# A change to a kernel

A Trainium2 kernel in raw Bass. Each change is traced through the code before it is run; then its result is given, and at the end why.

## The inputs

From the reference program:

~~~python
kernel_name = 'mk_gnn_resnorm_d2_gnn_r16_531f1e'
_drawn_inputs = setup_inputs
def setup_inputs(seed: int=0):
    np.random.seed(seed)
    _w = jnp.asarray
    def _rec_inputs():
        import jax
        import jax.numpy as jnp
        _gk = jax.random.key(seed)
        x = -0.000202 + 1 * jax.random.normal(jax.random.fold_in(_gk, 1), (6250, 64), jnp.float32)
        src = jax.random.randint(jax.random.fold_in(_gk, 2), (200000,), 0, 6250, jnp.int32)
        dst = jax.random.randint(jax.random.fold_in(_gk, 3), (200000,), 0, 6250, jnp.int32)
        _o = jnp.argsort(dst, stable=True)
        src = src[_o]
        dst = dst[_o]
        edge_attr3_2x64 = jax.random.uniform(jax.random.fold_in(_gk, 12), (200000, 2, 64), jnp.float32, 0.0, 1)
        return (x, src, dst, edge_attr3_2x64)
    x, src, dst, edge_attr3_2x64 = _rec_inputs()
    def _L0_gnn_setup():
        import jax, jax.numpy as jnp
        import numpy as np
        BETA = 0.2
        GAMMA = 0.95
        N_NODES = 6250
        N_EDGES = 100000
        D = 64
        key = jax.random.key(seed)
        k1, k2, k3, k4 = jax.random.split(key, 4)
        z = jax.random.normal(k1, (N_NODES, D), dtype=jnp.float32)
        e = jax.random.uniform(k2, (N_EDGES, 2, D), dtype=jnp.float32)
        src = jax.random.randint(k3, (N_EDGES,), 0, N_NODES, dtype=jnp.int64)
        dst = jax.random.randint(k4, (N_EDGES,), 0, N_NODES, dtype=jnp.int64)
        return {'z': z, 'e': e, 'src': src, 'dst': dst}
    _L0_gnn_all = _L0_gnn_setup()
    _L0_gnn_in = {k: v for k, v in _L0_gnn_all.items() if k in ()}
    del _L0_gnn_all
    def _L1_gnn_setup():
        import jax, jax.numpy as jnp
        import numpy as np
        N_NODES = 3125
        N_EDGES = 25000
        FEAT = 64
        HEADS = 4
        key = jax.random.key(seed)
        k = jax.random.split(key, 7)
        x = jax.random.normal(k[0], (N_NODES, FEAT), dtype=jnp.float32)
        edge_index = jax.random.randint(k[1], (2, N_EDGES), 0, N_NODES, dtype=jnp.int32)
        s = 1.0 / np.sqrt(FEAT)
        Wq = jax.random.normal(k[2], (HEADS, FEAT, FEAT), dtype=jnp.float32) * s
        Wk = jax.random.normal(k[3], (HEADS, FEAT, FEAT), dtype=jnp.float32) * s
        Wv = jax.random.normal(k[4], (HEADS, FEAT, FEAT), dtype=jnp.float32) * s
        Wout = jax.random.normal(k[5], (FEAT, FEAT), dtype=jnp.float32) * s
        return {'x': x, 'Wq': Wq, 'Wk': Wk, 'Wv': Wv, 'Wout': Wout, 'edge_index': edge_index}
    _L1_gnn_all = _L1_gnn_setup()
    _L1_gnn_in = {k: v for k, v in _L1_gnn_all.items() if k in ('Wq', 'Wk', 'Wv', 'Wout')}
    del _L1_gnn_all
    return {'x': x, 'src': src, 'dst': dst, 'edge_attr3_2x64': edge_attr3_2x64, 'L1_gnn_Wq': _L1_gnn_in['Wq'], 'L1_gnn_Wk': _L1_gnn_in['Wk'], 'L1_gnn_Wv': _L1_gnn_in['Wv'], 'L1_gnn_Wout': _L1_gnn_in['Wout']}
def setup_inputs(seed=0):
    import zlib
    import numpy as np
    out = dict(_drawn_inputs(seed))
    spreads = {}
    factors = {}
    for name, (base, spread) in spreads.items():
        noise = np.random.default_rng([zlib.crc32(name.encode()), seed]).standard_normal(out[name].shape)
        drawn = base * np.exp(spread * noise) if base else spread * noise
        out[name] = jnp.asarray(drawn.astype(out[name].dtype))
    for name, factor in factors.items():
        out[name] = (out[name] * factor).astype(out[name].dtype)
    return out
~~~

## The kernel

This version passes the check below. Parts that the changes do not touch are left out, as marked.

~~~python
from contextlib import ExitStack
import numpy as np
import concourse.bass as bass
from concourse import mybir
ALU = mybir.AluOpType
ACT = mybir.ActivationFunctionType
F32 = mybir.dt.float32
I32 = mybir.dt.int32
AX_X = mybir.AxisListType.X
P = 128
CPP = 4
CH = P * CPP
BETA, GAMMA = 0.2, 0.95
MASKED = -1.0e30
NO_MAX = 1.0e25
FMAX = 3.4028234663852886e38
def gnn_resnorm_kernel(nc, x, src, dst, edge, Wq, Wk, Wv, Wout, out):
    N, D = x.shape
    E = src.shape[0]
    H = Wq.shape[0]
    NB = -(-N // P)
    NPAD = NB * P
    GN = P // H // 2
    NG = NPAD // GN
    NW = NG // 2
    WPB = P // (2 * GN)
    HP = P // 2
    D2 = 2 * D
    EW = D2 + 1
    FULL = E // CH
    TAIL = (E - FULL * CH) // CPP
    S1 = 6
    S2 = 8
    SB = 4
    NC = -(-(FULL + 1) // S2) * S2
    EPAD = NC * CH
    TP_ = NC // CPP
    assert FULL % S1 == 0 and TAIL > 0 and (E - FULL * CH) % CPP == 0 and NC % CPP == 0
    UG = -(-NB // 4)
    LAST = N - (NB - 1) * P
    ctx = ExitStack()
    with ctx:
        def sb(name, shape, dt=F32):
            return ctx.enter_context(nc.sbuf_tensor(name, shape, dt))
        def pb(name):
            return ctx.enter_context(nc.psum_tensor(name, [P, 512], F32))
        def sem(name):
            return ctx.enter_context(nc.semaphore(name))
        src_pad = nc.dram_tensor("src_pad", [EPAD], I32, kind="Internal").ap()
        dst_pad = nc.dram_tensor("dst_pad", [EPAD], I32, kind="Internal").ap()
        zmax_dram = nc.dram_tensor("zmax_dram", [NPAD, 1], F32, kind="Internal").ap()
        x1_dram = nc.dram_tensor("x1_dram", [NPAD, D], F32, kind="Internal").ap()
        visits_dram = nc.dram_tensor("visits_dram", [3, NC], I32, kind="Internal").ap()
# ... lines 54 to 59 left out
        U = big[0:D, :]
# ... lines 61 to 71 left out
        ident = sb("ident", [P, P])
        lohi = sb("lohi", [TP_, 4 * CPP])
        lohi_i = sb("lohi_i", [TP_, 12 * CPP], I32)
        visits = sb("visits", [1, 3 * NC], I32)
        pads = sb("pads", [1, 2 * (EPAD - E)], I32)
        wv = sb("wv", [D, H, D])
        wo = sb("wo", [D, D])
        A = sb("A", [D, H, D])
# ... lines 80 to 84 left out
        O = sb("O", [P, (NW + 1) * D])
        l_st = sb("l_st", [P, NW + 1])
        nm_st = sb("nm_st", [P, NW + 1])
        XS = sb("XS", [P, S2 * CPP * D])
        idx2 = [sb(f"idx2_{k}", [P, CPP], I32) for k in range(S2)]
        dst_b = [sb(f"dst_b{k}", [96, CH], I32) for k in range(SB)]
        XT = [sb(f"XT{k}", [96, CH]) for k in range(2)]
        wq, wk, wqT, wkT = (XT[k][0:D, a:a + H * D].rearrange("f (h d) -> f h d", h=H) for k in range(2) for a in (0, H * D))
        Ubuf = sb("Ubuf", [96, P])
        win_ids = sb("win_ids", [96, NG])
        row_j = sb("row_j", [96, 2])
        Pm = sb("Pm", [P, CH])
        PT = sb("PT", [P, CH])
        rmax = sb("rmax", [P, 1])
        cur = sb("cur", [P, 1])
        nm_old = sb("nm_old", [P, 1])
        alpha = sb("alpha", [P, 2])
        rsum = sb("rsum", [P, 2])
        OT = PT[0:D, :]
        aggT = Pm[0:D, 0:P]
        eqm = Pm[0:D, P:2 * P].bitcast(mybir.dt.uint32)
        psA, psS, psT, psV, psX, psM, psN = (pb(n) for n in ("psA", "psS", "psT", "psV", "psX", "psM", "psN"))
# ... lines 107 to 109 left out
        s_const, s_init, dch, s_act = (sem(n) for n in ("constants", "initialised", "vector_chain", "act_stage"))
# ... lines 111 to 113 left out
        head1, q_done, hot_a, hot_b, used_a, used_b, added = (
            sem(n) for n in ("head1", "q_done", "hot_a", "hot_b", "used_a", "used_b", "added"))
# ... lines 116 to 118 left out
        gather_steps, turn_steps = sem("gather_steps"), sem("turn_steps")
        ld2 = [sem(f"dst2_loaded{k}") for k in range(SB)]
        lx2 = [sem(f"idx2_loaded{k}") for k in range(S2)]
        xg = [sem(f"x1_gathered{k}") for k in range(S2)]
        (head2, tx_done, xt_done, s_done, mask_done, u_done, tp_done, pt_done, pv_done, upd, max_done, dst_conv,
         cur_done, exp_done, al_done, nm_kept, nm_taken) = (
            sem(n) for n in ("head2", "tx_done", "xt_done", "s_done", "mask_done", "u_done", "tp_done", "pt_done",
                             "pv_done", "upd", "max_done", "dst_converted", "cur_done", "exp_done", "al_done", "nm_kept", "nm_taken"))
        s_on, s_ot, s_otc, s_ag, s_agc, s_y, s_yc, s_fin, s_out = (
# ... lines 128 to 133 left out
        dst_rows = dst_pad.rearrange("(s e) -> s e", e=CH)
        def xs(slot, c):
            return XS[:, (slot * CPP + c) * D:(slot * CPP + c + 1) * D]
# ... lines 137 to 139 left out
        def _(sp):
            RW = 16
# ... lines 142 to 162 left out
            def load1(c, k):
                sp.wait_ge(head1, c + 3)
                if isinstance(c, int):
                    sp.dma_start(e_sb[k][0:TAIL, :, 0:D2], tail_v).then_inc(ld1[k], 16)
                    sp.dma_start(dst_i[k][:, :], dst_v[c]).then_inc(ld1[k], 16)
                    sp.dma_start(idx1[k][:, :], src_v[c]).then_inc(lx1[k], 16)
                else:
                    sp.dma_start(e_sb[k][:, :, 0:D2], edge_v[bass.ds(c, 1)].rearrange("s p c d -> (s p) c d")).then_inc(ld1[k], 16)
                    sp.dma_start(dst_i[k][:, :], dst_v[bass.ds(c, 1)].rearrange("s p c -> (s p) c")).then_inc(ld1[k], 16)
                    sp.dma_start(idx1[k][:, :], src_v[bass.ds(c, 1)].rearrange("s p c -> (s p) c")).then_inc(lx1[k], 16)
# ... lines 173 to 185 left out
            sp.wait_ge(s_fin, 1)
# ... lines 187 to 190 left out
        def _(pool):
# ... lines 192 to 207 left out
            pool.memset(Ubuf[:, :], MASKED).then_inc(s_const, 1)
            pool.wait_ge(s_const, 6)
            mask_w = Ubuf[D:96, :].rearrange("j (g h n) -> j g h n", g=2, h=H)
            pool.affine_select(out=mask_w, in_=mask_w, compare_op=ALU.is_equal, fill=0.0, base=0,
                               pattern=[[-GN, 2], [0, H], [-1, GN]], channel_multiplier=1).then_inc(s_const, 1)
            pool.wait_ge(s_const, 7)
            def gather1(c, k, i):
                pool.wait_ge(head1, c + 3)
                pool.wait_ge(lx1[k], i * 16 + 16)
                pool.sem_inc(gather_steps, 1)
                for j in range(CPP):
                    pool.indirect_dma_start(zm[k][:, j:j + 1], None, zmax_dram,
                                            bass.IndirectOffsetOnAxis(ap=idx1[k][:, j:j + 1], axis=0)).then_inc(zg[k], 16)
# ... lines 221 to 239 left out
        def _(dve):
            links = [0]
            def link(ins):
                links[0] += 1
                ins.then_inc(dch, 1)
                dve.wait_ge(dch, links[0])
# ... lines 246 to 255 left out
            dve.memset(cur[:, :], NO_MAX)
# ... lines 257 to 259 left out
            for s in (used_a, used_b, added, s_done, pt_done, pv_done, upd, exp_done, al_done):
# ... lines 261 to 279 left out
            def col(k):
                return lohi_i[:, k * c4:(k + 1) * c4]
# ... lines 282 to 286 left out
            link(dve.tensor_scalar(col(8), col(3), 256.0, None, ALU.mult))
            link(dve.tensor_tensor(col(10), col(8), col(11), ALU.add))
# ... lines 289 to 307 left out
            def add_before(wpv, vv):
                dve.wait_ge(used_b, vv)
                dve.wait_ge(added, vv)
                o = acc[:, bass.ds(wpv * EW, EW)]
                dve.tensor_tensor(o, o, psA[:, 0:EW], ALU.add).then_inc(added, 1)
# ... lines 313 to 358 left out
            def layer_norm(o, n_act):
                s = stat[:, 0:NB]
                m = stat[:, NB:2 * NB]
                link(dve.tensor_reduce(s, x1v[:, :, :], AX_X, ALU.add))
                link(dve.tensor_scalar(m, s, 1.0 / D, None, ALU.mult))
                link(dve.tensor_tensor(x1v[:, :, :], x1v[:, :, :], m.unsqueeze(2).broadcast_to([P, NB, D]), ALU.subtract))
                link(dve.tensor_tensor(tmp[:, :], x1[:, :], x1[:, :], ALU.mult))
                link(dve.tensor_reduce(s, tmpv[:, :, :], AX_X, ALU.add))
                link(dve.tensor_scalar(m, s, 1.0 / D, 1e-5, ALU.mult, ALU.add))
                dve.sem_inc(s_act, 1)
                dve.wait_ge(s_act, n_act)
                link(dve.reciprocal(s, stat[:, 2 * NB:3 * NB]))
                return dve.tensor_tensor(o, x1v[:, :, :], s.unsqueeze(2).broadcast_to([P, NB, D]), ALU.mult)
            layer_norm(x1v[:, :, :], 2).then_inc(s_x1, 1)
            par = dve.alloc_register("parity")
            dve.reg_mov(v, 1)
            dve.reg_mov(wp, 0)
            dve.reg_mov(par, 0)
            def copy_probs(vv):
                dve.wait_ge(tp_done, vv)
                dve.wait_ge(pv_done, vv)
                dve.tensor_copy(PT[:, :], psT[:, :]).then_inc(pt_done, 1)
            HALVES = (slice(0, HP), slice(HP, P))
            def update(cols, pv_, vv):
                dve.wait_ge(pv_done, vv + 1)
                dve.wait_ge(al_done, vv)
                dve.wait_ge(upd, vv)
                for half, cw in zip(HALVES, cols):
                    al = alpha[half, bass.ds(pv_, 1)]
                    ls = l_st[half, bass.ds(cw, 1)]
                    dve.scalar_tensor_tensor(out=ls, in0=ls, scalar=al, in1=rsum[half, bass.ds(pv_, 1)],
                                             op0=ALU.mult, op1=ALU.add)
                for half, cw in zip(HALVES, cols):
                    al = alpha[half, bass.ds(pv_, 1)]
                    o = O[half, bass.ds(cw * D, D)]
                    last = dve.scalar_tensor_tensor(out=o, in0=o, scalar=al, in1=psV[half, 0:D],
                                                    op0=ALU.mult, op1=ALU.add)
                last.then_inc(upd, 1)
            c0 = dve.alloc_register("column_even")
            c1 = dve.alloc_register("column_odd")
            p0 = dve.alloc_register("column_even_before")
            p1 = dve.alloc_register("column_odd_before")
            dve.reg_mov(p0, 0)
            dve.reg_mov(p1, 0)
            with dve.Fori(0, NC // S2) as i:
                for k in range(S2):
                    c = i * S2 + k
                    code = dve.value_load(visits[0:1, bass.ds(c + NC, 1)], min_val=1, max_val=256 * NG)
                    dve.sem_inc(head2, 1)
                    dve.wait_ge(ld2[k % SB], i * (16 * S2 // SB) + 16 * (k // SB + 1))
                    dve.reg_alu(w, code, 8, ALU.logical_shift_right)
                    dve.reg_alu(hi, code, 255, ALU.bitwise_and)
                    with dve.Fori(0, dve.snap(hi, min_val=1, max_val=NW)):
                        dve.reg_alu(c1, w, 1, ALU.logical_shift_right)
                        dve.reg_add(c0, w, 1)
                        dve.reg_alu(c0, c0, 1, ALU.logical_shift_right)
                        wv = dve.snap(w, min_val=0, max_val=NG - 1)
                        now = (dve.snap(c0, min_val=0, max_val=NW), dve.snap(c1, min_val=0, max_val=NW))
                        prev = (dve.snap(p0, min_val=0, max_val=NW), dve.snap(p1, min_val=0, max_val=NW))
                        vv = dve.snap(v, min_val=1)
                        pr = dve.snap(par, min_val=0, max_val=1)
                        dve.wait_ge(s_done, vv)
                        dve.tensor_scalar(XT[k % 2][D:96, :].rearrange("j (c p) -> j c p", c=CPP),
                                          dst_b[k % SB][D:96, :].rearrange("j (p c) -> j c p", c=CPP),
                                          win_ids[D:96, bass.ds(wv, 1)], None, ALU.not_equal).then_inc(mask_done, 1)
                        dve.wait_ge(al_done, vv)
                        for half, cw in zip(HALVES, prev):
                            last = dve.tensor_copy(nm_st[half, bass.ds(cw, 1)], cur[half, :])
                        last.then_inc(nm_kept, 1)
                        copy_probs(vv)
                        dve.wait_ge(nm_kept, vv)
                        for half, cw in zip(HALVES, now):
                            last = dve.tensor_copy(nm_old[half, :], nm_st[half, bass.ds(cw, 1)])
                        last.then_inc(nm_taken, 1)
                        dve.wait_ge(s_done, vv + 1)
                        dve.tensor_reduce(rmax[:, :], psS[:, :], AX_X, ALU.max).then_inc(max_done, 1)
                        dve.wait_ge(max_done, vv)
                        dve.wait_ge(nm_taken, vv)
                        dve.scalar_tensor_tensor(out=cur[:, :], in0=rmax[:, :], scalar=-1.0,
                                                 in1=nm_old[:, :], op0=ALU.mult,
                                                 op1=ALU.min).then_inc(cur_done, 1)
                        update(prev, 1 - pr, vv)
                        dve.reg_mov(p0, c0)
                        dve.reg_mov(p1, c1)
                        dve.reg_add(w, w, 2)
                        dve.reg_add(v, v, 1)
                        dve.reg_alu(par, par, 1, ALU.bitwise_xor)
            vv = dve.snap(v, min_val=1)
            copy_probs(vv)
            update((dve.snap(p0, min_val=0, max_val=NW), dve.snap(p1, min_val=0, max_val=NW)),
                   1 - dve.snap(par, min_val=0, max_val=1), vv)
# ... lines 450 to 471 left out
        def _(act):
# ... lines 473 to 492 left out
            v = act.alloc_register("visit")
            w = act.alloc_register("window")
            n = act.alloc_register("windows")
            c0 = act.alloc_register("column_even")
            c1 = act.alloc_register("column_odd")
            par = act.alloc_register("parity")
            act.reg_mov(v, 1)
            act.reg_mov(par, 0)
            act.wait_ge(s_uc, 2 * UG)
            act.wait_ge(tx_done, 1)
            act.copy(XT[0][0:D, :], psX[0:D, :]).then_inc(xt_done, 1)
            with act.Fori(0, NC // S2) as i:
                for k in range(S2):
                    c = i * S2 + k
                    code = act.value_load(visits[0:1, bass.ds(c + NC, 1)], min_val=1, max_val=256 * NG)
                    act.reg_alu(w, code, 8, ALU.logical_shift_right)
                    act.reg_alu(n, code, 255, ALU.bitwise_and)
                    act.wait_ge(tx_done, c + 2)
                    act.wait_ge(s_done, act.snap(v, min_val=1))
                    act.copy(XT[(k + 1) % 2][0:D, :], psX[0:D, :]).then_inc(xt_done, 1)
                    with act.Fori(0, act.snap(n, min_val=1, max_val=NW)):
                        act.reg_add(c0, w, 1)
                        act.reg_alu(c0, c0, 1, ALU.logical_shift_right)
                        act.reg_alu(c1, w, 1, ALU.logical_shift_right)
                        even = act.snap(c0, min_val=0, max_val=NW)
                        odd = act.snap(c1, min_val=0, max_val=NW)
                        vv = act.snap(v, min_val=1)
                        pr = act.snap(par, min_val=0, max_val=1)
                        act.wait_ge(s_done, vv)
                        act.copy(Ubuf[0:D, 0:HP], U[:, bass.ds(even * P, HP)])
                        act.copy(Ubuf[0:D, HP:P], U[:, bass.ds(odd * P + HP, HP)]).then_inc(u_done, 1)
                        act.wait_ge(cur_done, vv)
                        act.wait_ge(tp_done, vv)
                        act.wait_ge(upd, vv)
                        act.activation(Pm[:, :], psS[:, :], ACT.Exp, bias=cur[:, :],
                                       accum_out=rsum[:, bass.ds(pr, 1)]).then_inc(exp_done, 1)
                        act.activation(alpha[:, bass.ds(pr, 1)], nm_old[:, :], ACT.Exp,
                                       bias=cur[:, :], scale=-1.0).then_inc(al_done, 1)
                        act.reg_add(w, w, 2)
                        act.reg_add(v, v, 1)
                        act.reg_alu(par, par, 1, ALU.bitwise_xor)
# ... lines 534 to 542 left out
        def _(pe):
# ... lines 544 to 593 left out
            before = pe.alloc_register("slot_before")
            pe.reg_mov(v, 1)
            pe.reg_mov(before, 0)
            def turn_rows(k):
                for j in range(CPP):
                    last = pe.transpose(psX[0:D, j * P:(j + 1) * P], xs(k, j), ident[:, :])
                last.then_inc(tx_done, 1)
            def turn_probs(vv):
                pe.wait_ge(exp_done, vv)
                pe.wait_ge(pt_done, vv)
                for j in range(CPP):
                    last = pe.transpose(psT[:, j * P:(j + 1) * P], Pm[:, j * P:(j + 1) * P], ident[:, :])
                last.then_inc(tp_done, 1)
            def weigh(vv, off):
                pe.wait_ge(pt_done, vv + 1)
                pe.wait_ge(upd, vv)
                for j in range(CPP):
                    last = pe.matmul(psV[:, 0:D], PT[:, j * P:(j + 1) * P], XS[:, bass.ds(off + j * D, D)],
                                     start=(j == 0), stop=(j == CPP - 1))
                last.then_inc(pv_done, 1)
            pe.wait_ge(xg[0], 16 * CPP)
            turn_rows(0)
            with pe.Fori(0, NC // S2) as i:
                for k in range(S2):
                    c = i * S2 + k
                    count = pe.value_load(visits[0:1, bass.ds(c + 2 * NC, 1)], min_val=1, max_val=NW)
                    pe.wait_ge(xt_done, c + 1)
                    pe.wait_ge(xg[(k + 1) % S2], i * (16 * CPP) + (16 * CPP) * (2 if k == S2 - 1 else 1))
                    pe.sem_inc(turn_steps, 1)
                    turn_rows((k + 1) % S2)
                    with pe.Fori(0, count):
                        vv = pe.snap(v, min_val=1)
                        turn_probs(vv)
                        pe.wait_ge(mask_done, vv)
                        pe.wait_ge(u_done, vv)
                        pe.matmul(psS[:, :], Ubuf[:, :], XT[k % 2][:, :], start=True, stop=True).then_inc(s_done, 1)
                        weigh(vv, pe.snap(before, min_val=0, max_val=(S2 - 1) * CPP * D))
                        pe.reg_mov(before, k * CPP * D)
                        pe.reg_add(v, v, 1)
            vv = pe.snap(v, min_val=1)
            turn_probs(vv)
            weigh(vv, pe.snap(before, min_val=0, max_val=(S2 - 1) * CPP * D))
# ... lines 636 to 653 left out
_INS = ["x", "src", "dst", "edge_attr3_2x64", "L1_gnn_Wq", "L1_gnn_Wk", "L1_gnn_Wv", "L1_gnn_Wout"]
def kernel(**inputs):
# ... lines 656 to 659 left out
    for name in _INS:
        a = np.ascontiguousarray(inputs[name])
        arrays[f"in_{name}"] = a
        args.append(nc.dram_tensor(f"in_{name}", a.shape, mybir.dt.from_np(a.dtype), kind="ExternalInput").ap())
    out = nc.dram_tensor("out", inputs["x"].shape, F32, kind="ExternalOutput").ap()
# ... lines 665 to 668 left out
~~~

## The check

Each version is built for the chip and then run in the instruction-level simulator with its race detector on. The run must end, and the outputs must be finite and agree with the reference within bounds. A version can fail by a data race, a semaphore race, a deadlock, NaN or inf, wrong values, a read of memory that it has not written, or a refusal by the build. The simulator fills memory that was never written with NaN and refuses most reads of bytes that still belong to an earlier tile. The race detector takes semaphore waits and drains, with what follows from them, as order. Queue order serves between TensorE's matmuls and transposes, except in the row-tile case below; on another engine it does not order a compute instruction's write after an earlier compute instruction's read, whatever the distance. It also counts as data races, when nothing orders them, two engines on one PSUM bank and 32-partition quadrant, reads included; two matmuls from different row tiles of one tiling mode into one bank and quadrant; and two Pool instructions in which different Q7 cores both read or both write the same 16 partitions, the cores being counted from each operand's start partition. A wait on an engine's compute instruction covers its earlier compute instructions. Most reads of SBUF or PSUM bytes last written under another tensor's name are refused, padding included.

## Change 1, to the kernel above

~~~diff
--- before.py
+++ after.py
@@ -90,11 +90,18 @@
         dst_b = [sb(f"dst_b{k}", [96, CH], I32) for k in range(SB)]
         XT = [sb(f"XT{k}", [96, CH]) for k in range(2)]
         wq, wk, wqT, wkT = (XT[k][0:D, a:a + H * D].rearrange("f (h d) -> f h d", h=H) for k in range(2) for a in (0, H * D))
-        Ubuf = sb("Ubuf", [96, P])
+        Ubuf = [sb(f"Ubuf{k}", [96, P]) for k in range(3)]
         win_ids = sb("win_ids", [96, NG])
         row_j = sb("row_j", [96, 2])
         Pm = sb("Pm", [P, CH])
         PT = sb("PT", [P, CH])
+        PmX = sb("PmX", [P, CH])
+        PTX = PmX
+        curX = sb("curX", [P, 1])
+        nm_oldX = sb("nm_oldX", [P, 1])
+        rmaxX = sb("rmaxX", [P, 1])
+        alphaX = sb("alphaX", [P, 1])
+        rsumX = sb("rsumX", [P, 1])
         rmax = sb("rmax", [P, 1])
         cur = sb("cur", [P, 1])
         nm_old = sb("nm_old", [P, 1])
@@ -103,7 +110,9 @@
         OT = PT[0:D, :]
         aggT = Pm[0:D, 0:P]
         eqm = Pm[0:D, P:2 * P].bitcast(mybir.dt.uint32)
-        psA, psS, psT, psV, psX, psM, psN = (pb(n) for n in ("psA", "psS", "psT", "psV", "psX", "psM", "psN"))
+        psA, psS, psS1, psT, psV, psX, psM, psN = (
+            pb(n) for n in ("psA", "psS", "psS1", "psT", "psV", "psX", "psM", "psN"))
+        psSc = (psS, psS1)
         s_pads, s_padc, s_x, s_w, s_dall, s_zT, s_zc, s_zd, s_vst, s_vld = (
             sem(n) for n in ("pads_set", "pads_copied", "x_loaded", "w_loaded", "dst_all_loaded", "zT_done",
                              "zT_copied", "zmax_stored", "visits_stored", "visits_loaded"))
@@ -124,6 +133,9 @@
          cur_done, exp_done, al_done, nm_kept, nm_taken) = (
             sem(n) for n in ("head2", "tx_done", "xt_done", "s_done", "mask_done", "u_done", "tp_done", "pt_done",
                              "pv_done", "upd", "max_done", "dst_converted", "cur_done", "exp_done", "al_done", "nm_kept", "nm_taken"))
+        (x_mask, x_u, x_s, x_max, x_nm, x_cur, x_kept, x_exp, x_tp, x_pt, x_pv, x_upd) = (
+            sem(n) for n in ("x_mask", "x_u", "x_s", "x_max", "x_nm", "x_cur", "x_kept", "x_exp", "x_tp", "x_pt",
+                             "x_pv", "x_upd"))
         s_on, s_ot, s_otc, s_ag, s_agc, s_y, s_yc, s_fin, s_out = (
             sem(n) for n in ("O_scaled", "OT_done", "OT_copied", "agg_done", "agg_copied", "y_done", "y_added",
                              "fin_ready", "out_stored"))
@@ -183,6 +195,8 @@
                     sp.dma_start(idx2[k][:, :], src_v[bass.ds(c, 1)].rearrange("s p c -> (s p) c")).then_inc(lx2[k], 16)
                     sp.wait_ge(head2, c + (3 + S2 - SB))
                     sp.dma_start(dst_b[k % SB][D:96, :], dst_rows[bass.ds(c, 1), :].broadcast_to([2 * GN, CH])).then_inc(ld2[k % SB], 16)
+            sp.wait_ge(head2, NC + 3)
+            sp.dma_start(dst_b[0][D:96, :], dst_rows[0:1, :].broadcast_to([2 * GN, CH])).then_inc(ld2[0], 16)
             sp.wait_ge(s_fin, 1)
             sp.dma_start(out[0:(NB - 1) * P, :].rearrange("(b p) d -> p b d", p=P), tmpv[:, 0:NB - 1, :]).then_inc(s_out, 16)
             sp.dma_start(out[(NB - 1) * P:N, :], tmpv[0:LAST, NB - 1, :]).then_inc(s_out, 16)
@@ -205,11 +219,15 @@
             pool.iota(row_j[D:96, :], [[0, 2]], base=0, channel_multiplier=1,
                       allow_small_or_imprecise_dtypes=True).then_inc(s_const, 1)
             pool.wait_ge(s_const, 5)
-            pool.memset(Ubuf[:, :], MASKED).then_inc(s_const, 1)
+            for t in Ubuf:
+                last = pool.memset(t[:, :], MASKED)
+            last.then_inc(s_const, 1)
             pool.wait_ge(s_const, 6)
-            mask_w = Ubuf[D:96, :].rearrange("j (g h n) -> j g h n", g=2, h=H)
-            pool.affine_select(out=mask_w, in_=mask_w, compare_op=ALU.is_equal, fill=0.0, base=0,
-                               pattern=[[-GN, 2], [0, H], [-1, GN]], channel_multiplier=1).then_inc(s_const, 1)
+            for t in Ubuf:
+                mask_w = t[D:96, :].rearrange("j (g h n) -> j g h n", g=2, h=H)
+                last = pool.affine_select(out=mask_w, in_=mask_w, compare_op=ALU.is_equal, fill=0.0, base=0,
+                                          pattern=[[-GN, 2], [0, H], [-1, GN]], channel_multiplier=1)
+            last.then_inc(s_const, 1)
             pool.wait_ge(s_const, 7)
             def gather1(c, k, i):
                 pool.wait_ge(head1, c + 3)
@@ -253,11 +271,12 @@
             dve.memset(l_st[:, :], 0.0)
             dve.memset(nm_st[:, :], NO_MAX)
             dve.memset(Pm[:, :], 0.0)
+            dve.memset(XS[:, (S2 - 1) * CPP * D:], 0.0)
             dve.memset(cur[:, :], NO_MAX)
             dve.memset(rsum[:, :], 0.0)
             dve.memset(U[:, NW * P:(NW + 1) * P], 0.0)
             link(dve.memset(alpha[:, :], 1.0))
-            for s in (used_a, used_b, added, s_done, pt_done, pv_done, upd, exp_done, al_done):
+            for s in (used_a, used_b, added, nm_kept, pt_done, pv_done, upd, exp_done, al_done, x_upd):
                 dve.sem_inc(s, 1)
             dve.sem_inc(head1, S1)
             dve.sem_inc(head2, S2)
@@ -284,8 +303,10 @@
             link(dve.tensor_tensor(col(6), col(2), col(3), ALU.subtract))
             link(dve.tensor_scalar(col(7), col(6), 1, None, ALU.logical_shift_right))
             link(dve.tensor_scalar(col(11), col(7), 1.0, None, ALU.add))
-            link(dve.tensor_scalar(col(8), col(3), 256.0, None, ALU.mult))
-            link(dve.tensor_tensor(col(10), col(8), col(11), ALU.add))
+            link(dve.tensor_scalar(col(6), col(3), 1, None, ALU.logical_shift_right))
+            link(dve.tensor_tensor(col(7), col(3), col(6), ALU.subtract))
+            link(dve.scalar_tensor_tensor(out=col(8), in0=col(6), scalar=256.0, in1=col(7), op0=ALU.mult, op1=ALU.add))
+            link(dve.scalar_tensor_tensor(out=col(10), in0=col(11), scalar=65536.0, in1=col(8), op0=ALU.mult, op1=ALU.add))
             link(dve.tensor_tensor(col(6), col(4), col(5), ALU.subtract))
             link(dve.tensor_scalar(col(7), col(5), 256.0, 1.0, ALU.mult, ALU.add))
             link(dve.tensor_tensor(col(9), col(6), col(7), ALU.add))
@@ -370,83 +391,125 @@
                 link(dve.reciprocal(s, stat[:, 2 * NB:3 * NB]))
                 return dve.tensor_tensor(o, x1v[:, :, :], s.unsqueeze(2).broadcast_to([P, NB, D]), ALU.mult)
             layer_norm(x1v[:, :, :], 2).then_inc(s_x1, 1)
-            par = dve.alloc_register("parity")
-            dve.reg_mov(v, 1)
-            dve.reg_mov(wp, 0)
-            dve.reg_mov(par, 0)
-            def copy_probs(vv):
+            HALVES = (slice(0, HP), slice(HP, P))
+            def table(c):
+                return dve.value_load(visits[0:1, bass.ds(c + NC, 1)], min_val=65536, max_val=(NW + 1) * 65536)
+            ra, rb = dve.alloc_register("first_group"), dve.alloc_register("scratch")
+            def group_ids(code):
+                dve.reg_alu(ra, code, 255, ALU.bitwise_and)
+                dve.reg_alu(rb, code, 8, ALU.logical_shift_right)
+                dve.reg_alu(rb, rb, 255, ALU.bitwise_and)
+                dve.reg_add(ra, ra, rb)
+                return win_ids[D:96, bass.ds(dve.snap(ra, min_val=0, max_val=NG - 1), 1)]
+            def mask(k, ids, s):
+                dve.tensor_scalar(XT[k % 2][D:96, :].rearrange("j (c p) -> j c p", c=CPP),
+                                  dst_b[k % SB][D:96, :].rearrange("j (p c) -> j c p", c=CPP),
+                                  ids, None, ALU.not_equal).then_inc(s, 1)
+            def update(cols, al, rs, ps, done):
+                for half, cw in zip(HALVES, cols):
+                    ls = l_st[half, bass.ds(cw, 1)]
+                    dve.scalar_tensor_tensor(out=ls, in0=ls, scalar=al[half], in1=rs[half], op0=ALU.mult, op1=ALU.add)
+                for half, cw in zip(HALVES, cols):
+                    o = O[half, bass.ds(cw * D, D)]
+                    last = dve.scalar_tensor_tensor(out=o, in0=o, scalar=al[half], in1=ps[half, 0:D],
+                                                    op0=ALU.mult, op1=ALU.add)
+                last.then_inc(done, 1)
+            cc = dve.alloc_register("chunk")
+            code_r = dve.alloc_register("table")
+            col_r = [[dve.alloc_register(f"column{g}{q}") for g in range(2)] for q in range(2)]
+            xv = dve.alloc_register("further_visit")
+            xa = dve.alloc_register("further_group")
+            xc = [dve.alloc_register(f"further_column{g}") for g in range(2)]
+            dve.reg_mov(cc, 1)
+            dve.reg_mov(xv, 1)
+            for r in (*col_r[0], *col_r[1]):
+                dve.reg_mov(r, 0)
+            dve.reg_mov(code_r, table(0))
+            dve.wait_ge(ld2[0], 16)
+            mask(0, group_ids(code_r), mask_done)
+            def finish(q, vv):
                 dve.wait_ge(tp_done, vv)
                 dve.wait_ge(pv_done, vv)
                 dve.tensor_copy(PT[:, :], psT[:, :]).then_inc(pt_done, 1)
-            HALVES = (slice(0, HP), slice(HP, P))
-            def update(cols, pv_, vv):
+            def finish_update(q, vv, cols):
                 dve.wait_ge(pv_done, vv + 1)
                 dve.wait_ge(al_done, vv)
                 dve.wait_ge(upd, vv)
-                for half, cw in zip(HALVES, cols):
-                    al = alpha[half, bass.ds(pv_, 1)]
-                    ls = l_st[half, bass.ds(cw, 1)]
-                    dve.scalar_tensor_tensor(out=ls, in0=ls, scalar=al, in1=rsum[half, bass.ds(pv_, 1)],
-                                             op0=ALU.mult, op1=ALU.add)
-                for half, cw in zip(HALVES, cols):
-                    al = alpha[half, bass.ds(pv_, 1)]
-                    o = O[half, bass.ds(cw * D, D)]
-                    last = dve.scalar_tensor_tensor(out=o, in0=o, scalar=al, in1=psV[half, 0:D],
-                                                    op0=ALU.mult, op1=ALU.add)
-                last.then_inc(upd, 1)
-            c0 = dve.alloc_register("column_even")
-            c1 = dve.alloc_register("column_odd")
-            p0 = dve.alloc_register("column_even_before")
-            p1 = dve.alloc_register("column_odd_before")
-            dve.reg_mov(p0, 0)
-            dve.reg_mov(p1, 0)
+                update(cols, alpha[:, q:q + 1], rsum[:, q:q + 1], psV, upd)
             with dve.Fori(0, NC // S2) as i:
                 for k in range(S2):
                     c = i * S2 + k
-                    code = dve.value_load(visits[0:1, bass.ds(c + NC, 1)], min_val=1, max_val=256 * NG)
+                    q = k % 2
+                    vv = dve.snap(cc, min_val=1)
+                    dve.reg_alu(col_r[q][0], code_r, 255, ALU.bitwise_and)
+                    dve.reg_alu(hi, code_r, 16, ALU.logical_shift_right)
+                    dve.reg_alu(col_r[q][1], code_r, 8, ALU.logical_shift_right)
+                    dve.reg_alu(col_r[q][1], col_r[q][1], 255, ALU.bitwise_and)
+                    now = tuple(dve.snap(r, min_val=0, max_val=NW) for r in col_r[q])
+                    before = tuple(dve.snap(r, min_val=0, max_val=NW) for r in col_r[1 - q])
+                    dve.wait_ge(al_done, vv)
+                    dve.wait_ge(nm_kept, vv)
                     dve.sem_inc(head2, 1)
-                    dve.wait_ge(ld2[k % SB], i * (16 * S2 // SB) + 16 * (k // SB + 1))
-                    dve.reg_alu(w, code, 8, ALU.logical_shift_right)
-                    dve.reg_alu(hi, code, 255, ALU.bitwise_and)
-                    with dve.Fori(0, dve.snap(hi, min_val=1, max_val=NW)):
-                        dve.reg_alu(c1, w, 1, ALU.logical_shift_right)
-                        dve.reg_add(c0, w, 1)
-                        dve.reg_alu(c0, c0, 1, ALU.logical_shift_right)
-                        wv = dve.snap(w, min_val=0, max_val=NG - 1)
-                        now = (dve.snap(c0, min_val=0, max_val=NW), dve.snap(c1, min_val=0, max_val=NW))
-                        prev = (dve.snap(p0, min_val=0, max_val=NW), dve.snap(p1, min_val=0, max_val=NW))
-                        vv = dve.snap(v, min_val=1)
-                        pr = dve.snap(par, min_val=0, max_val=1)
-                        dve.wait_ge(s_done, vv)
-                        dve.tensor_scalar(XT[k % 2][D:96, :].rearrange("j (c p) -> j c p", c=CPP),
-                                          dst_b[k % SB][D:96, :].rearrange("j (p c) -> j c p", c=CPP),
-                                          win_ids[D:96, bass.ds(wv, 1)], None, ALU.not_equal).then_inc(mask_done, 1)
-                        dve.wait_ge(al_done, vv)
-                        for half, cw in zip(HALVES, prev):
-                            last = dve.tensor_copy(nm_st[half, bass.ds(cw, 1)], cur[half, :])
-                        last.then_inc(nm_kept, 1)
-                        copy_probs(vv)
-                        dve.wait_ge(nm_kept, vv)
-                        for half, cw in zip(HALVES, now):
-                            last = dve.tensor_copy(nm_old[half, :], nm_st[half, bass.ds(cw, 1)])
-                        last.then_inc(nm_taken, 1)
-                        dve.wait_ge(s_done, vv + 1)
-                        dve.tensor_reduce(rmax[:, :], psS[:, :], AX_X, ALU.max).then_inc(max_done, 1)
-                        dve.wait_ge(max_done, vv)
-                        dve.wait_ge(nm_taken, vv)
-                        dve.scalar_tensor_tensor(out=cur[:, :], in0=rmax[:, :], scalar=-1.0,
-                                                 in1=nm_old[:, :], op0=ALU.mult,
-                                                 op1=ALU.min).then_inc(cur_done, 1)
-                        update(prev, 1 - pr, vv)
-                        dve.reg_mov(p0, c0)
-                        dve.reg_mov(p1, c1)
-                        dve.reg_add(w, w, 2)
-                        dve.reg_add(v, v, 1)
-                        dve.reg_alu(par, par, 1, ALU.bitwise_xor)
-            vv = dve.snap(v, min_val=1)
-            copy_probs(vv)
-            update((dve.snap(p0, min_val=0, max_val=NW), dve.snap(p1, min_val=0, max_val=NW)),
-                   1 - dve.snap(par, min_val=0, max_val=1), vv)
+                    for half, cw in zip(HALVES, now):
+                        last = dve.tensor_copy(nm_old[half, :], nm_st[half, bass.ds(cw, 1)])
+                    last.then_inc(nm_taken, 1)
+                    nxt = table(c + 1) if k < S2 - 1 else dve.value_load(
+                        visits[0:1, bass.ds(i * S2 + (k + 1 + NC), 1)], min_val=1, max_val=(NW + 1) * 65536)
+                    dve.wait_ge(s_done, vv)
+                    dve.tensor_reduce(rmax[:, :], psSc[q][:, :], AX_X, ALU.max).then_inc(max_done, 1)
+                    dve.wait_ge(max_done, vv)
+                    dve.wait_ge(nm_taken, vv)
+                    dve.scalar_tensor_tensor(out=cur[:, :], in0=rmax[:, :], scalar=-1.0, in1=nm_old[:, :],
+                                             op0=ALU.mult, op1=ALU.min).then_inc(cur_done, 1)
+                    dve.reg_mov(code_r, nxt)
+                    dve.wait_ge(ld2[(k + 1) % SB], i * (16 * S2 // SB) + 16 * ((k + 1) // SB + 1))
+                    mask(k + 1, group_ids(code_r), mask_done)
+                    for half, cw in zip(HALVES, now):
+                        last = dve.scalar_tensor_tensor(out=nm_st[half, bass.ds(cw, 1)], in0=rmax[half, :], scalar=-1.0,
+                                                        in1=nm_old[half, :], op0=ALU.mult, op1=ALU.min)
+                    last.then_inc(nm_kept, 1)
+                    finish(1 - q, vv)
+                    finish_update(1 - q, vv, before)
+                    dve.reg_add(cc, cc, 1)
+                    with dve.If_ne(hi, 1):
+                        dve.reg_add(xa, col_r[q][0], col_r[q][1])
+                        with dve.Fori(1, dve.snap(hi, min_val=2, max_val=NW)):
+                            dve.reg_add(xa, xa, 2)
+                            dve.reg_alu(xc[1], xa, 1, ALU.logical_shift_right)
+                            dve.reg_sub(xc[0], xa, xc[1])
+                            xcols = tuple(dve.snap(r, min_val=0, max_val=NW) for r in xc)
+                            xx = dve.snap(xv, min_val=1)
+                            dve.wait_ge(x_upd, xx)
+                            dve.wait_ge(nm_kept, vv + 1)
+                            dve.wait_ge(upd, vv + 1)
+                            dve.wait_ge(s_done, vv)
+                            mask(k, win_ids[D:96, bass.ds(dve.snap(xa, min_val=0, max_val=NG - 1), 1)], x_mask)
+                            for half, cw in zip(HALVES, xcols):
+                                last = dve.tensor_copy(nm_oldX[half, :], nm_st[half, bass.ds(cw, 1)])
+                            last.then_inc(x_nm, 1)
+                            dve.wait_ge(x_s, xx)
+                            dve.tensor_reduce(rmaxX[:, :], psM[:, :], AX_X, ALU.max).then_inc(x_max, 1)
+                            dve.wait_ge(x_max, xx)
+                            dve.wait_ge(x_nm, xx)
+                            dve.scalar_tensor_tensor(out=curX[:, :], in0=rmaxX[:, :], scalar=-1.0, in1=nm_oldX[:, :],
+                                                     op0=ALU.mult, op1=ALU.min).then_inc(x_cur, 1)
+                            for half, cw in zip(HALVES, xcols):
+                                last = dve.scalar_tensor_tensor(out=nm_st[half, bass.ds(cw, 1)], in0=rmaxX[half, :],
+                                                                scalar=-1.0, in1=nm_oldX[half, :],
+                                                                op0=ALU.mult, op1=ALU.min)
+                            last.then_inc(x_kept, 1)
+                            dve.wait_ge(x_tp, xx)
+                            dve.tensor_copy(PTX[:, :], psN[:, :]).then_inc(x_pt, 1)
+                            dve.wait_ge(x_pv, xx)
+                            dve.wait_ge(x_exp, xx)
+                            update(xcols, alphaX[:, :], rsumX[:, :], psA, x_upd)
+                            dve.wait_ge(x_kept, xx)
+                            dve.wait_ge(x_upd, xx + 1)
+                            dve.reg_add(xv, xv, 1)
+            vv = dve.snap(cc, min_val=1)
+            last_q = (NC - 1) % 2
+            finish(last_q, vv)
+            finish_update(last_q, vv, tuple(dve.snap(r, min_val=0, max_val=NW) for r in col_r[last_q]))
             dve.wait_ge(upd, vv + 1)
             Ov = O[:, 0:NW * D].rearrange("p (w d) -> p w d", d=D)
             link(dve.tensor_scalar(l_st[:, :], l_st[:, :], 1e-30, None, ALU.max))
@@ -490,47 +553,63 @@
                         dstu = U[:, 4 * g * WPB * P:(4 * g + nb) * WPB * P].rearrange("f (w h n) -> f w h n", h=H, n=GN)[:, :, 2 * hp + h, :]
                         last = act.copy(dstu, ps[h * D:(h + 1) * D, 0:nb * P].rearrange("f (w n) -> f w n", n=GN))
                     last.then_inc(s_uc, 1)
-            v = act.alloc_register("visit")
-            w = act.alloc_register("window")
+            cc = act.alloc_register("chunk")
+            code_r = act.alloc_register("table")
             n = act.alloc_register("windows")
-            c0 = act.alloc_register("column_even")
-            c1 = act.alloc_register("column_odd")
-            par = act.alloc_register("parity")
-            act.reg_mov(v, 1)
-            act.reg_mov(par, 0)
+            xv = act.alloc_register("further_visit")
+            xa = act.alloc_register("further_group")
+            xc = [act.alloc_register(f"further_column{g}") for g in range(2)]
+            def table(c):
+                return act.value_load(visits[0:1, bass.ds(c + NC, 1)], min_val=1, max_val=(NW + 1) * 65536)
+            def take_U(t, even, odd, s):
+                act.copy(t[0:D, 0:HP], U[:, bass.ds(even * P, HP)])
+                act.copy(t[0:D, HP:P], U[:, bass.ds(odd * P + HP, HP)]).then_inc(s, 1)
+            def take_U_of(code, t):
+                act.reg_alu(xc[0], code, 255, ALU.bitwise_and)
+                act.reg_alu(xc[1], code, 8, ALU.logical_shift_right)
+                act.reg_alu(xc[1], xc[1], 255, ALU.bitwise_and)
+                take_U(t, *(act.snap(r, min_val=0, max_val=NW) for r in xc), u_done)
+            act.reg_mov(cc, 1)
+            act.reg_mov(xv, 1)
             act.wait_ge(s_uc, 2 * UG)
+            act.reg_mov(code_r, table(0))
+            take_U_of(code_r, Ubuf[0])
             act.wait_ge(tx_done, 1)
             act.copy(XT[0][0:D, :], psX[0:D, :]).then_inc(xt_done, 1)
             with act.Fori(0, NC // S2) as i:
                 for k in range(S2):
-                    c = i * S2 + k
-                    code = act.value_load(visits[0:1, bass.ds(c + NC, 1)], min_val=1, max_val=256 * NG)
-                    act.reg_alu(w, code, 8, ALU.logical_shift_right)
-                    act.reg_alu(n, code, 255, ALU.bitwise_and)
-                    act.wait_ge(tx_done, c + 2)
-                    act.wait_ge(s_done, act.snap(v, min_val=1))
-                    act.copy(XT[(k + 1) % 2][0:D, :], psX[0:D, :]).then_inc(xt_done, 1)
-                    with act.Fori(0, act.snap(n, min_val=1, max_val=NW)):
-                        act.reg_add(c0, w, 1)
-                        act.reg_alu(c0, c0, 1, ALU.logical_shift_right)
-                        act.reg_alu(c1, w, 1, ALU.logical_shift_right)
-                        even = act.snap(c0, min_val=0, max_val=NW)
-                        odd = act.snap(c1, min_val=0, max_val=NW)
-                        vv = act.snap(v, min_val=1)
-                        pr = act.snap(par, min_val=0, max_val=1)
-                        act.wait_ge(s_done, vv)
-                        act.copy(Ubuf[0:D, 0:HP], U[:, bass.ds(even * P, HP)])
-                        act.copy(Ubuf[0:D, HP:P], U[:, bass.ds(odd * P + HP, HP)]).then_inc(u_done, 1)
-                        act.wait_ge(cur_done, vv)
-                        act.wait_ge(tp_done, vv)
-                        act.wait_ge(upd, vv)
-                        act.activation(Pm[:, :], psS[:, :], ACT.Exp, bias=cur[:, :],
-                                       accum_out=rsum[:, bass.ds(pr, 1)]).then_inc(exp_done, 1)
-                        act.activation(alpha[:, bass.ds(pr, 1)], nm_old[:, :], ACT.Exp,
-                                       bias=cur[:, :], scale=-1.0).then_inc(al_done, 1)
-                        act.reg_add(w, w, 2)
-                        act.reg_add(v, v, 1)
-                        act.reg_alu(par, par, 1, ALU.bitwise_xor)
+                    q = k % 2
+                    vv = act.snap(cc, min_val=1)
+                    act.reg_alu(n, code_r, 16, ALU.logical_shift_right)
+                    act.reg_alu(xa, code_r, 255, ALU.bitwise_and)
+                    act.reg_alu(code_r, code_r, 8, ALU.logical_shift_right)
+                    act.reg_alu(code_r, code_r, 255, ALU.bitwise_and)
+                    act.reg_add(xa, xa, code_r)
+                    act.reg_mov(code_r, table(i * S2 + (k + 1)))
+                    take_U_of(code_r, Ubuf[1 - q])
+                    act.wait_ge(tp_done, vv)
+                    act.wait_ge(cur_done, vv)
+                    act.wait_ge(upd, vv)
+                    act.activation(Pm[:, :], psSc[q][:, :], ACT.Exp, bias=cur[:, :],
+                                   accum_out=rsum[:, q:q + 1]).then_inc(exp_done, 1)
+                    act.activation(alpha[:, q:q + 1], nm_old[:, :], ACT.Exp,
+                                   bias=cur[:, :], scale=-1.0).then_inc(al_done, 1)
+                    act.wait_ge(tx_done, vv + 1)
+                    act.copy(XT[1 - q][0:D, :], psX[0:D, :]).then_inc(xt_done, 1)
+                    act.reg_add(cc, cc, 1)
+                    with act.If_ne(n, 1):
+                        with act.Fori(1, act.snap(n, min_val=2, max_val=NW)):
+                            act.reg_add(xa, xa, 2)
+                            act.reg_alu(xc[1], xa, 1, ALU.logical_shift_right)
+                            act.reg_sub(xc[0], xa, xc[1])
+                            xx = act.snap(xv, min_val=1)
+                            act.wait_ge(x_upd, xx)
+                            take_U(Ubuf[2], *(act.snap(r, min_val=0, max_val=NW) for r in xc), x_u)
+                            act.wait_ge(x_cur, xx)
+                            act.activation(PmX[:, :], psM[:, :], ACT.Exp, bias=curX[:, :], accum_out=rsumX[:, :])
+                            act.activation(alphaX[:, :], nm_oldX[:, :], ACT.Exp, bias=curX[:, :],
+                                           scale=-1.0).then_inc(x_exp, 1)
+                            act.reg_add(xv, xv, 1)
             act.wait_ge(s_on, 1)
             for b in range(NB):
                 act.wait_ge(s_ot, b + 1)
@@ -591,48 +670,63 @@
                     pe.matmul((psS, psT)[hp][:, 0:nb * P], A[:, 2 * hp:2 * hp + 2, :].rearrange("f h d -> f (h d)"),
                               XT[0][0:D, 0:nb * P], start=True, stop=True).then_inc(s_up, 1)
             pe.wait_ge(s_uc, 2 * UG)
-            before = pe.alloc_register("slot_before")
-            pe.reg_mov(v, 1)
-            pe.reg_mov(before, 0)
+            cc = pe.alloc_register("chunk")
+            xv = pe.alloc_register("further_visit")
+            pe.reg_mov(cc, 1)
+            pe.reg_mov(xv, 1)
+            count_r = pe.alloc_register("windows_here")
             def turn_rows(k):
                 for j in range(CPP):
                     last = pe.transpose(psX[0:D, j * P:(j + 1) * P], xs(k, j), ident[:, :])
                 last.then_inc(tx_done, 1)
-            def turn_probs(vv):
+            def turn_probs(probs, ps, done):
+                for j in range(CPP):
+                    last = pe.transpose(ps[:, j * P:(j + 1) * P], probs[:, j * P:(j + 1) * P], ident[:, :])
+                last.then_inc(done, 1)
+            def weigh(k, pt, ps, done):
+                for j in range(CPP):
+                    last = pe.matmul(ps[:, 0:D], pt[:, j * P:(j + 1) * P], xs(k, j), start=(j == 0), stop=(j == CPP - 1))
+                last.then_inc(done, 1)
+            def finish(k, vv, ahead):
                 pe.wait_ge(exp_done, vv)
                 pe.wait_ge(pt_done, vv)
-                for j in range(CPP):
-                    last = pe.transpose(psT[:, j * P:(j + 1) * P], Pm[:, j * P:(j + 1) * P], ident[:, :])
-                last.then_inc(tp_done, 1)
-            def weigh(vv, off):
+                turn_probs(Pm, psT, tp_done)
+                if ahead is not None:
+                    k2, count = ahead
+                    pe.wait_ge(xg[k2], count)
+                    pe.wait_ge(xt_done, vv)
+                    pe.sem_inc(turn_steps, 1)
+                    turn_rows(k2)
                 pe.wait_ge(pt_done, vv + 1)
                 pe.wait_ge(upd, vv)
-                for j in range(CPP):
-                    last = pe.matmul(psV[:, 0:D], PT[:, j * P:(j + 1) * P], XS[:, bass.ds(off + j * D, D)],
-                                     start=(j == 0), stop=(j == CPP - 1))
-                last.then_inc(pv_done, 1)
+                weigh(k, PT, psV, pv_done)
             pe.wait_ge(xg[0], 16 * CPP)
             turn_rows(0)
             with pe.Fori(0, NC // S2) as i:
                 for k in range(S2):
-                    c = i * S2 + k
-                    count = pe.value_load(visits[0:1, bass.ds(c + 2 * NC, 1)], min_val=1, max_val=NW)
-                    pe.wait_ge(xt_done, c + 1)
-                    pe.wait_ge(xg[(k + 1) % S2], i * (16 * CPP) + (16 * CPP) * (2 if k == S2 - 1 else 1))
-                    pe.sem_inc(turn_steps, 1)
-                    turn_rows((k + 1) % S2)
-                    with pe.Fori(0, count):
-                        vv = pe.snap(v, min_val=1)
-                        turn_probs(vv)
-                        pe.wait_ge(mask_done, vv)
-                        pe.wait_ge(u_done, vv)
-                        pe.matmul(psS[:, :], Ubuf[:, :], XT[k % 2][:, :], start=True, stop=True).then_inc(s_done, 1)
-                        weigh(vv, pe.snap(before, min_val=0, max_val=(S2 - 1) * CPP * D))
-                        pe.reg_mov(before, k * CPP * D)
-                        pe.reg_add(v, v, 1)
-            vv = pe.snap(v, min_val=1)
-            turn_probs(vv)
-            weigh(vv, pe.snap(before, min_val=0, max_val=(S2 - 1) * CPP * D))
+                    q = k % 2
+                    vv = pe.snap(cc, min_val=1)
+                    pe.wait_ge(mask_done, vv)
+                    pe.wait_ge(u_done, vv)
+                    pe.wait_ge(xt_done, vv)
+                    pe.matmul(psSc[q][:, :], Ubuf[q][:, :], XT[q][:, :], start=True, stop=True).then_inc(s_done, 1)
+                    n = pe.value_load(visits[0:1, bass.ds(i * S2 + (k + 2 * NC), 1)], min_val=1, max_val=NW)
+                    finish((k - 1) % S2, vv, ((k + 1) % S2, i * (16 * CPP) + (16 * CPP) * (2 if k == S2 - 1 else 1)))
+                    pe.reg_add(cc, cc, 1)
+                    pe.reg_mov(count_r, n)
+                    with pe.If_ne(count_r, 1):
+                        with pe.Fori(1, pe.snap(count_r, min_val=2, max_val=NW)):
+                            xx = pe.snap(xv, min_val=1)
+                            pe.wait_ge(x_mask, xx)
+                            pe.wait_ge(x_u, xx)
+                            pe.matmul(psM[:, :], Ubuf[2][:, :], XT[q][:, :], start=True, stop=True).then_inc(x_s, 1)
+                            pe.wait_ge(x_exp, xx)
+                            pe.sem_inc(turn_steps, 1)
+                            turn_probs(PmX, psN, x_tp)
+                            pe.wait_ge(x_pt, xx)
+                            weigh(k, PTX, psA, x_pv)
+                            pe.reg_add(xv, xv, 1)
+            finish((NC - 1) % S2, pe.snap(cc, min_val=1), None)
             pe.wait_ge(s_on, 1)
             for b in range(NB):
                 if b > 0:
~~~

### Trace

1. Hunks in order.
   - Buffers: `Ubuf` becomes three tiles; `PmX` (alias `PTX`), `curX`, `nm_oldX`, `rmaxX`, `alphaX`, `rsumX` are added; `psS1` makes eight PSUM tensors.
   - Semaphores: twelve `x_*` are added.
   - SP: one more load into `dst_b[0]`.
   - Pool: memset and select over three `Ubuf`.
   - DVE init: slot 7 of `XS` is zeroed; the presets swap `s_done` for `nm_kept` and add `x_upd`.
   - Table: `col(8)` and `col(10)` are packed anew.
   - DVE, ACT and PE loops: one pipelined visit per chunk, with further visits under `If_ne`.

2. Sizes. N=6250 gives NB=49, NPAD=6272, GN=16, NG=392, NW=196; E=200000 gives FULL=390, NC=392. Eight [128,512] fp32 tensors are exactly the eight 2 KiB banks. SBUF grows by about 3 KiB per partition; the total rests partly on lines left out and cannot be formed.

3. Is the table still exact? `col(6)=w>>1`, `col(7)=w-(w>>1)`, so `col(8)` holds ceil(w/2) in the low byte (at most 196) and floor(w/2) in the next. `col(10)` adds count*65536, at most 196*65536 plus about 50000, below 2^24. The Trainium skill makes VectorE integer arithmetic exact below that. Readers rebuild w as the sum of the two bytes, and the columns equal the old `(w+1)>>1` and `w>>1`. `col(6)` and `col(7)` are overwritten only after linked uses, and `col(6)` is rewritten next anyway. Closed.

4. `dst_b` loads. Iteration k waits `ld2[(k+1)%SB]` at 32i+16*((k+1)//4+1): k=0 asks 32i+16, k=3 asks 32i+32, k=7 asks 32i+48. In the last trip i=48 the value is 1584, that is 99 loads; slot 0 has 98 plus the added one. Values meet.
   Can the added load overwrite slot 0 too early? It waits only `head2 >= NC+3`, whereas the pattern c+7 would ask NC+7. Taken alone, NC+3 means DVE has begun chunk NC-6, before the mask for chunk NC-4 has read slot 0. But SP has already waited NC-1+7=NC+6 in its own program for the last ordinary load, so DVE has begun chunk NC-3. There it has passed `nm_kept`, which covers the first mask of NC-4. Further masks of NC-4 finished before their `x_s`, on which DVE waited. The suspicion closes on the earlier SP wait.

5. The dummy last lookahead. The code is `visits[2*NC]`, a count of at most 196 with zero upper bytes. `win_ids` index and `U` column stay in range, and the mask and `Ubuf[0]` so produced are never multiplied.

6. First trip, vv=1. DVE masks XT[0] (`mask_done`=1), ACT takes U (`u_done`=1) and copies rows (`xt_done`=1). PE multiplies into psS (`s_done`=1), then `finish(7,1,...)`: `exp_done` and `pt_done` preset 1, transposes the zeroed `Pm`, `tp_done`=1, turns chunk 1, then waits `pt_done>=2`. DVE passes `al_done>=1`, `nm_kept>=1`, reduces, sets `cur_done`=1, masks chunk 1, copies PT (`pt_done`=2). PE weighs with zeroed `xs(7)` (`pv_done`=2); DVE updates with alpha 1 and rsum 0, `upd`=2. ACT passes tp, cur and upd at 1. No cycle.
   Could Pool gather chunk 7 into slot 7 before that weigh? The gather lines for `XS` are left out. If they gate on `head2 >= c+3` as `gather1` does on `head1`, ten needs DVE to start its second chunk, after `pv_done>=2`. No printed line contradicts this, and the old schedule's reuse, lagging one visit into the next chunk, needed equal room.

7. Middle trip, buffers.
   - psSc[q]: its last reader is Exp of chunk vv-2, giving `exp_done`=vv-1, waited in `finish` of vv-1; DVE's reduce precedes that Exp through `cur_done`.
   - Ubuf[1-q]: read by the matmul of vv-1, known done to ACT through `cur_done>=vv-1`.
   - XT[1-q]: mask rows follow `s_done>=vv-1` and any `x_s`; row data follow `cur_done` and `x_cur`. Partitions 0:64 and 64:96 never overlap.
   - Pm: Exp waits `tp_done>=vv`. PT: the copy waits `pv_done>=vv`. psV: weigh waits `upd>=vv`. psX: turns wait `xt_done>=vv`.
   - alpha and rsum column q: last used by the update of chunk vv-2, covered by `upd>=vv`.
   - nm_old, cur: `al_done>=vv` for ACT, `nm_kept>=vv` for DVE's own reads, which also covers rmax.
   Each pair has a wait.

8. Further visits. `xa` steps by 2 from w, so columns advance by one and differ from the first visit's. DVE waits `x_upd>=xx`, `nm_kept>=vv+1`, `upd>=vv+1`, `s_done>=vv` before masking XT[q]. PE writes psM after `x_mask` and `x_u`; DVE reads after `x_s`; ACT after `x_cur`; PE's next psM write follows `x_exp`, which it waited on. psN: transposes after `x_exp`, copied after `x_tp`, reused only after `x_pt`. psA: read after `x_pv`, reused after the next `x_pt`, which follows `x_upd`.
   Is `PTX = PmX` a hazard? DVE overwrites PmX after `x_tp`, when the transposes have read it; PE weighs after `x_pt`; ACT's next Exp follows `x_upd>=xx+1`, itself after `x_pv`. The alias holds. curX, nm_oldX, alphaX and rsumX are released by `x_exp` and `x_upd`, rmaxX by the final `x_kept` wait.

9. Does deferred updating keep each column's order? nm_st is advanced at visit time; the first visit of chunk vv is updated in trip vv+1, before the further visits of vv+1 (`upd` wait) and after the further visits of vv. Sorted destinations make columns nondecreasing over the chunks that hold edges, so a column reached as a further visit of vv and then as the first of vv+1 is updated in that order, with alpha taken in the same chain. Values agree with the online softmax.

10. `pe.sem_inc(turn_steps, 1)` now also runs per further visit. Does anyone count it? No printed line waits on `turn_steps`; beside `gather_steps` it looks like a carrier for waits. An unseen counter would be upset; none is assumed.

11. ACT now reads `visits` and writes `Ubuf[0]` before `tx_done`. Pool's selects precede its `gather1`, whose results feed the first phase, then DVE's layer norm, whose square root ACT waits on through `s_act`. That orders both the visit table and the tile. The `XS` memset is covered by the linked alpha memset before the presets.

12. Operands. The half updates read O, l_st, alpha and rsum from the same start quadrant, with at most one PSUM input. Pool touches only SBUF. The six Pool instructions are split by `s_const` 6. `rsumX` has no memset, but the old alternating rsum was likewise never cleared between visits, so the accumulator output overwrites.

13. Tail. PE `finish(7, NC+1)` finds `exp_done`=NC+1; DVE's copy raises `pt_done` to NC+2; the weigh raises `pv_done` to NC+2; the update raises `upd` to NC+2=vv+1, which the following line awaits.

14. Weighing: no fault is met. The riskiest new access is the first weigh of slot 7 against Pool's gather, closed by `finish_update`'s `pv_done, vv + 1` before the second `head2` increment. The unseen space sum and gather gate leave some doubt. The forecast is a pass.

Verdict before the run: it passes the check (chance of passing: 77 in 100).

### Result

The version passed the check.

## Why change 1 passed

A near version read memory that it had not written, or went out of bounds:

~~~text
RuntimeError: Attempt to read data for sbuf tensor XS (id: 46) accessed memory that's uninitialized
~~~

From that version to this one (the hunks that bear on the fault; 5 others are left out):

~~~diff
--- before.py
+++ after.py
@@ -272,4 +272,5 @@
             dve.memset(nm_st[:, :], NO_MAX)
             dve.memset(Pm[:, :], 0.0)
+            dve.memset(XS[:, (S2 - 1) * CPP * D:], 0.0)
             dve.memset(cur[:, :], NO_MAX)
             dve.memset(rsum[:, :], 0.0)
~~~

The new `finish` runs one chunk behind the scores, so PE's first trip calls `finish((k - 1) % S2, ...)` with k=0. It weighs `xs(7)` before any chunk 7 has been gathered: `exp_done` and `pt_done` are preset to 1, and the copy of the transposed zero `Pm` lifts `pt_done` to 2. The old loop started with `pe.reg_mov(before, 0)`, so its empty first weigh read slot 0, which `pe.wait_ge(xg[0], 16 * CPP)` had already seen filled.

What keeps the new form right is `dve.memset(XS[:, (S2 - 1) * CPP * D:], 0.0)`. `XS` has S2*CPP*D = 2048 columns, and this covers 1792 to 2047, exactly the four blocks of `xs(7, j)`. With zero probabilities, zero rows, alpha 1 and rsum 0, the dummy update adds nothing.

The near version has no such memset, and its message names the tensor: a read of `XS` that is uninitialized. The first weigh of slot 7 is the likely reader; the message does not print the instruction. The deciding rule is the check's: a version can fail by a read of memory that it has not written.

The five other hunks between the two versions are left out, so what they change cannot be checked here; the one printed hunk writes the slot of `XS` that the first weigh reads.

On a chip. No chip run of this version is shown, and a pass in the simulator leaves that open.

The trace in hindsight. The forecast was right. Step 6 decided it, noting the zeroed `xs(7)` under the first weigh; step 14 ranked another side of the same access, its order against the gather, as the riskiest.

Step 6 rested on left-out gather lines ("If they gate on"), and step 2 on a total that could not be formed; the pass settles both for the simulator. Step 10's doubt about `turn_steps` is settled likewise.

Step 7 holds in "Ubuf[1-q]: read by the matmul of vv-1, known done to ACT through `cur_done>=vv-1`": in trip vv, q=(vv-1)%2, so the matmul of vv-1 does read `Ubuf[1-q]`, and the `cur_done` wait that ACT passed in trip vv-1 stands before the next take.

To carry over. When a loop is pipelined so that its first trip finishes a chunk that does not exist, list every operand of that dummy pass and find the write that fills each one, ring slots included.
